# A graph convolution layer and two graph attention layers over 50000 edges

A Trainium2 kernel in raw Bass, and a series of changes to it. Each change is traced through the code, then its result is given.

The kernel places 50000 edges in order of destination, 416 steps of 128 slots, and keeps the 3125 node rows in `X` as 25 tiles of 128. A first layer adds up destination rows by source with one-hot matmuls into `SUP`; each of two attention layers then computes scores `SC` and `SELF`, takes a maximum per destination by segmented scans, exponentiates into `EX`, and sums weighted rows into `ACC`. For the scans, the tensor engine transposes `FW` through four `psum_f` banks, the scalar engine evacuates them to `D1`, the vector engine scans, and a second round of transposes brings the result back to `FW`. Within each `nc.Block()` the engines run their own programs, ordered against one another only by semaphores such as `masked`, `rows_ev`, `cols_ev`, `barred` and `shifted`. `D1` and `FW` are the two halves of `EX`, so the buffers of the scan are reused for the exponentials.

## The inputs

The reference program's inputs, by name, type and shape:

~~~text
x: float32 [3125, 256]
src: int32 [50000]
dst: int32 [50000]
edge_weight: float32 [50000]
L0_gnn_W: float32 [512, 256]
L0_gnn_b: float32 [256]
L1_gnn_Wl0: float32 [256, 256]
L1_gnn_Wr0: float32 [256, 256]
L1_gnn_att0: float32 [8, 32]
L1_gnn_b0: float32 [256]
L1_gnn_Wl1: float32 [256, 256]
L1_gnn_Wr1: float32 [256, 256]
L1_gnn_att1: float32 [8, 32]
L1_gnn_b1: float32 [256]
~~~

## The kernel

This version passes the check below. Parts that the changes do not touch are left out, as marked.

~~~python
import concourse.bass as bass
from concourse import mybir
from contextlib import ExitStack
FP32 = mybir.dt.float32
BF16 = mybir.dt.bfloat16
I32 = mybir.dt.int32
ALU = mybir.AluOpType
ACT = mybir.ActivationFunctionType
AX = mybir.AxisListType.X
P = 128
N, D, H, E = 3125, 256, 8, 50000
C = D // H
NT = -(-N // P)
NP = NT * P
TAIL = N - (NT - 1) * P
NB = -(-E // P)
EB = NB + 1
EP = EB * P
CHUNKS = P // H
NI = -(-(NB + NT - 1) // CHUNKS) * CHUNKS
RUN = NI // CHUNKS
G = 4
NG = NI // G
IR = NI // G
NJ = NT - 1
VS = EB // G + NJ
VD = NG + NJ
XW = D + H
RW = D + 2 * H
UW = D + 1
BIG = 1.0e30
NO_EDGE_DST = float(NP + 800)
NOWHERE = -5000.0
SKIP = 60000.0
PIECES = 5
SLOPE = 0.2
EPS = 1e-5
LAST_EDGES = E - (P - 1) * EB
# ... lines 39 to 45 left out
def back(it, par, k, ways):
    return (par - k) % ways, it + (par - k) // ways
def build(nc, x, src, dst, edge_weight, W0, b0, gat, out):
    top = ExitStack()
    def sb(name, shape, dt):
        return top.enter_context(nc.sbuf_tensor(name, shape, dt))
    def dram(name, shape, dt):
        return nc.dram_tensor(name, shape, dt)
# ... lines 54 to 61 left out
    def stage():
# ... lines 63 to 70 left out
        def sem(name):
            sems.append(nc.alloc_semaphore(name=f"s{k}_{name}"))
            return sems[-1]
        ps = lambda name, shape: ctx.enter_context(nc.psum_tensor(f"p{k}_{name}", shape, FP32))
        return ctx, sem, ps
    with top:
# ... lines 77 to 95 left out
        X = sb("X", [P, NT * D], FP32)
        Xv = X[:, :].rearrange("p (t d) -> p t d", d=D)
        gath = sb("gath", [P, 4 * G * RW], FP32)
        GATH = gath[:, :].rearrange("p (s g w) -> p s g w", s=4, g=G)
        node = sb("node", [P, 3 * NT * RW // 2], FP32)
        PARTS = node[:, :].bitcast(BF16).rearrange("p (k t w) -> p k t w", k=3, t=NT)
        ACC = node[:, 0:NT * RW].rearrange("p (t w) -> p t w", t=NT)
        SUP = node[:, 0:NT * D].rearrange("p (t d) -> p t d", t=NT)
        DSTM = sb("DSTM", [P, NI], FP32)
        WGT = sb("WGT", [P, NI], FP32)
        RESET = sb("RESET", [P, NI], FP32)
        MASK = sb("MASK", [P, NI], FP32)
        START = sb("START", [P, NI], FP32)
        SRCI = sb("SRCI", [P, NI], I32)
        POSI = sb("POSI", [P, NI], I32)
        JROW = sb("JROW", [1, NI + 2 * P], I32)
        FIRST = sb("FIRST", [P, 2, P], FP32)
        arena = sb("arena", [P, 5 * NI * H + 8], FP32)
        SC = arena[:, 0:NI * H]
        SELF = arena[:, NI * H:2 * NI * H]
        EX = arena[:, 2 * NI * H:4 * NI * H]
        RST = arena[:, 4 * NI * H:5 * NI * H + 1]
        D1 = EX[:, 0:NI * H]
        FW = EX[:, NI * H:2 * NI * H]
        LBC = sb("LBC", [P, 2, G * P], BF16)
        OHT = sb("OHT", [P, 2, G * P], BF16)
        OH = sb("OH", [P, 2, G, P], FP32)
        work = sb("work", [P, 4 * G * XW], FP32)
        Z = work[:, 0:2 * G * XW].rearrange("p (s w) -> p s w", s=2)
        T = work[:, 2 * G * XW:].rearrange("p (s w) -> p s w", s=2)
        GIDX = sb("GIDX", [P, 4, G], I32)
        ctx, sem, ps = stage()
        with ctx:
            M = node[:, 0:NT * EB]
            CUM = arena[:, 0:NT * EB]
# ... lines 131 to 133 left out
            WL = tmp_w[:, 2 * EB:3 * EB]
            SF = tmp_w[:, 3 * EB:4 * EB]
            DF = tmp_w[:, 4 * EB:5 * EB]
            PV = tmp_w[:, 5 * EB:6 * EB]
            BK = tmp_w[:, 6 * EB:7 * EB]
            POS = tmp_w[:, 7 * EB:8 * EB]
            JUNK = tmp_w[:, 8 * EB:9 * EB]
            small = ctx.enter_context(nc.sbuf_tensor("prep_small", [P, 400], FP32))
            PC = small[:, 0:1].bitcast(I32)
            RT = small[:, 8:8 + NT]
            CD = small[:, 40:40 + NT + NJ]
            OFF = small[:, 96:96 + NT]
            BI = small[:, 128:128 + 2 * NJ].bitcast(I32)
            BI2 = small[:, 176:176 + 2 * NJ].bitcast(I32)
            BND = small[:, 224:224 + 2 * NJ]
            VB = small[:, 344:344 + 2 * NJ]
            VBI = small[:, 176:176 + 2 * NJ].bitcast(I32)
            VBJ = small[:, 128:128 + 2 * NJ].bitcast(I32)
            JC = small[:, 280:280 + G + 2]
            JI = small[:, 296:296 + G + 2].bitcast(I32)
            BIX = small[:, 312:312 + G].bitcast(I32)
            BF = small[:, 320:320 + G]
# ... lines 156 to 158 left out
            LB16 = ctx.enter_context(nc.sbuf_tensor("loc16", [P, G, P], BF16))
            TI = FIRST[:, :, :].rearrange("p k v -> p (k v)").bitcast(I32)
# ... lines 161 to 170 left out
            with nc.Block() as block:
                @block.sync
                def _(sp):
# ... lines 174 to 183 left out
                    for arr, flat in ((SF, src_d), (DF, dst_d), (PV, prev_d), (WL, w_d)):
                        sp.dma_start(flat[:, :].rearrange("b q -> (b q)").rearrange("(p c) -> p c", c=EB), arr).then_inc(edges_stored, 16)
                    sp.dma_start(sup_d[E:E + P, :], arena[:, 0:UW]).then_inc(edges_stored, 16)
                    sp.dma_start(sup_d[E + P:EP, :], arena[0:EP - E - P, 0:UW]).then_inc(edges_stored, 16)
# ... lines 188 to 195 left out
                    sp.dma_start(JROW[0:1, :], step_d[:, :]).then_inc(steps_back, 16)
                    sp.dma_start(TI, step_d[:, NI:].broadcast_to([P, 2 * P])).then_inc(steps_back, 16)
                    sp.wait_ge(rows_ready, 1)
                    sp.dma_start(loc_d[:, :].rearrange("(g p) q -> p g q", p=IR), LB16[0:IR, :, :]).then_inc(loc_stored, 16)
# ... lines 200 to 202 left out
                def _(pool):
                    IMP = dict(allow_small_or_imprecise_dtypes=True)
# ... lines 205 to 224 left out
                def _(dve):
# ... lines 226 to 242 left out
                    Mv = M.rearrange("p (k c) -> p k c", c=EB)
                    link(dve.tensor_tensor(Mv, BK.unsqueeze(1).broadcast_to([P, NT, EB]),
                                           tile_no[:, :].unsqueeze(2).broadcast_to([P, NT, EB]), ALU.is_equal))
                    dve.wait_ge(edges_stored, 6 * 16)
                    link(dve.tensor_tensor_scan(CUM, ones[:, 0:1].broadcast_to([P, NT * EB]), M, 0.0, ALU.mult, ALU.add))
                    CUMv = CUM.rearrange("p (k c) -> p k c", c=EB)
                    ends = CUMv[:, :, EB - 1]
# ... lines 250 to 258 left out
                    for k in range(NT):
                        ins = dve.scalar_tensor_tensor(CUMv[:, k, :], CUMv[:, k, :], OFF[:, k:k + 1], Mv[:, k, :], ALU.add, ALU.mult)
                    link(ins)
                    dve.tensor_reduce(POS, CUM.rearrange("p (k c) -> p c k", c=EB), AX, ALU.add).then_inc(edges_ready, 1)
# ... lines 263 to 265 left out
                    BNDv = BND.rearrange("p (w j) -> p w j", w=2)
                    link(dve.tensor_tensor(BNDv, BNDv, tile_no[:, 1:NT].unsqueeze(1).broadcast_to([P, 2, NJ]), ALU.add))
                    for g in range(G):
                        link(dve.tensor_scalar(JUNK[:, 0:NJ], BND[:, NJ:2 * NJ], step_no[:, g:g + 1], 0.0,
# ... lines 270 to 278 left out
                    VBv = VB.rearrange("p (w j) -> p w j", w=2)
                    link(dve.tensor_tensor(VBv, VBv, tile_no[:, 1:NT].unsqueeze(1).broadcast_to([P, 2, NJ]), ALU.add))
                    for w in range(2):
                        link(dve.tensor_scalar(JUNK[:, 0:NJ], VB[:, w * NJ:(w + 1) * NJ], iota_p[:, 0:1], 0.0,
                                               ALU.is_le, ALU.add, accum_out=JC[:, G + w:G + w + 1]))
                    dve.tensor_copy(JI, JC).then_inc(steps_ready, 1)
                    link(dve.tensor_scalar(J128, JC[:, 0:G], float(P), None, ALU.mult))
                    dve.wait_ge(rows_in, 20 * 16)
                    for g in range(G):
                        ins = dve.tensor_scalar(LC[:, g, :], PD[:, g, :], J128[0:IR, g:g + 1], None, ALU.subtract)
                    link(ins)
                    link(dve.tensor_scalar(VAL, LC, 0.0, None, ALU.is_ge))
                    link(dve.scalar_tensor_tensor(VAL, LC, float(P), VAL, ALU.is_lt, ALU.mult))
                    link(dve.tensor_tensor(ST, PD, PV2, ALU.not_equal))
                    link(dve.tensor_tensor(ST, ST, VAL, ALU.mult))
                    dve.tensor_scalar(RS, ST, -BIG, None, ALU.mult)
                    dve.tensor_scalar(NS, ST, -1.0, BIG, ALU.add, ALU.mult)
                    dve.tensor_scalar(MK, VAL, -1.0, BIG, ALU.add, ALU.mult)
                    dve.scalar_tensor_tensor(PV2, PD, -NOWHERE, VAL, ALU.add, ALU.mult)
                    dve.tensor_scalar(PS, PS, float(NP - 1), None, ALU.min)
                    link(dve.scalar_tensor_tensor(PP, PP, -SKIP, VAL, ALU.add, ALU.mult))
                    dve.tensor_scalar(PP, PP, SKIP, None, ALU.add)
                    link(dve.tensor_scalar(PV2, PV2, NOWHERE, None, ALU.add))
                    dve.tensor_copy(LB16[0:IR, :, :], LC).then_inc(rows_ready, 1)
                    dve.wait_ge(rows_ready, 1)
                    for k, col in enumerate((DSTM, SRCI, POSI, WGT, RESET, MASK, START)):
                        dve.wait_ge(trans, k + 1)
                        dve.tensor_copy(col[:, :], psum_tr[k % 4][:, 0:NI]).then_inc(evac, 1)
                @block.tensor
                def _(pe):
                    pe.wait_ge(counts_ready, 1)
                    pe.matmul(psum_off[:, 0:NT], before[:, :], RT, start=True, stop=False)
                    pe.matmul(psum_off[:, 0:NT], ones[:, :], CD[:, 0:NT], start=False, stop=True)
                    pe.matmul(psum_bnd[:, 0:2 * NJ], ones[:, :], CD[:, 1:1 + 2 * NJ], start=True, stop=True).then_inc(sums_ready, 1)
                    pe.wait_ge(rows_ready, 1)
                    for k, row in enumerate((PV2, PS, PP, PW, RS, MK, NS)):
                        if k >= 4:
                            pe.wait_ge(evac, k - 3)
                        for g in range(G):
                            ins = pe.transpose(psum_tr[k % 4][:, g * IR:(g + 1) * IR], row[:, g, :], ident[0:IR, 0:IR])
                        ins.then_inc(trans, 1)
            with nc.Block() as block:
                scan_tr, scan_ev, ch2 = sem("scan_tr"), sem("scan_ev"), sem("ch2")
                res, high, rest, middle, rest2 = sem("res"), sem("high"), sem("rest"), sem("middle"), sem("rest2")
                RX = arena[:, 0:NI * H].rearrange("p (r k h) -> p r k h", r=RUN, k=CHUNKS)
                R1 = EX[:, 0:NT * D]
                R1v = R1.rearrange("p (t d) -> p t d", d=D)
                @block.tensor
                def _(pe):
                    pe.wait_ge(res, 1)
                    for r in range(RUN):
                        b = r // 4
                        if b >= 4 and r % 4 == 0:
                            pe.wait_ge(scan_ev, b - 3)
                        ins = pe.transpose(psum_tr[b % 4][:, (r % 4) * P:(r % 4 + 1) * P],
                                           arena[:, r * P:(r + 1) * P], ident[:, :])
                        if r % 4 == 3 or r == RUN - 1:
                            ins.then_inc(scan_tr, 1)
                @block.vector
                def _(dve):
                    link = Chain(dve, ch2)
                    dve.memset(RST[:, NI * H:], 0.0)
                    link(dve.tensor_copy(T[:, 0, 0:2 * P], TI))
                    link(dve.tensor_scalar(FIRST[:, :, :].rearrange("p k v -> p (k v)"), T[:, 0, 0:2 * P], float(P), None, ALU.mult))
                    dve.tensor_copy(RX, RESET[:, :].rearrange("p (k r) -> p r k", k=CHUNKS).unsqueeze(3).broadcast_to([P, RUN, CHUNKS, H])).then_inc(res, 1)
                    for k in range(PIECES):
                        dve.wait_ge(high, k + 1)
# ... lines 346 to 351 left out
                def _(pool):
                    for k in range(PIECES):
                        pool.wait_ge(middle, k + 1)
                        pool.tensor_tensor(R1v[:, piece(k)], R1v[:, piece(k)], PARTS[:, 1, piece(k), 0:D], ALU.subtract).then_inc(rest2, 1)
                @block.scalar
                def _(act):
                    act.wait_ge(x_loaded, 32)
                    for k in range(PIECES + 2):
                        if k < PIECES:
                            act.activation(PARTS[:, 0, piece(k), 0:D], Xv[:, piece(k)], ACT.Copy).then_inc(high, 1)
                        if 1 <= k <= PIECES:
                            act.wait_ge(rest, k)
                            act.activation(PARTS[:, 1, piece(k - 1), 0:D], R1v[:, piece(k - 1)], ACT.Copy).then_inc(middle, 1)
                        if k >= 2:
                            act.wait_ge(rest2, k - 1)
                            act.activation(PARTS[:, 2, piece(k - 2), 0:D], R1v[:, piece(k - 2)], ACT.Copy)
        ctx, sem, ps = stage()
        with ctx:
            U = gath[:, 0:4 * G * UW].rearrange("p (s g w) -> p s g w", s=4, g=G)
# ... lines 371 to 376 left out
            with nc.Block() as block:
# ... lines 378 to 382 left out
                def _(sp):
                    def body(it):
                        for s in range(4):
                            q = 4 * it + s
                            if it is not 0 or s > 1:
                                sp.wait_ge(hot_ready, q - 1)
                            sp.dma_start(LBC[:, s % 2, :], loc_d[bass.ds(G * q, G), :].rearrange("g q -> (g q)").rearrange("(a n) -> a n", a=1)
                                         .broadcast_to([P, G * P])).then_inc(loc_in[s % 2], 16)
                    quads(sp, body)
                @block.vector
# ... lines 393 to 434 left out
                def _(pool):
                    def body(it):
                        for s in range(4):
                            q = 4 * it + s
                            pool.wait_ge(u_ready, q + 1)
                            pool.nop(nofuse=True)
                            for g in range(G):
                                pool.indirect_dma_start(sup_d[:, :], bass.IndirectOffsetOnAxis(GIDX[:, s, g:g + 1], 0), U[:, s, g, :], None,
                                                        bounds_check=EP - 1, oob_is_err=False).then_inc(scattered[s], 16)
                    quads(pool, body)
                    for s in range(4):
                        pool.wait_ge(scattered[s], 64 * turns)
        ctx, sem, ps = stage()
        with ctx:
            U = gath[:, 0:4 * G * UW].rearrange("p (s g w) -> p s g w", s=4, g=G)
            LS = ctx.enter_context(nc.sbuf_tensor("src_local", [P, 2, G], FP32))
# ... lines 451 to 456 left out
            with nc.Block() as block:
# ... lines 458 to 466 left out
                def _(sp):
                    def one(v, s, turn, past):
                        j = sp.value_load(JROW[0:1, bass.ds(NI + v, 1)], min_val=0, max_val=NJ)
                        m = group_of(v - j, EB // G - 1)
                        if past == 4:
                            sp.wait_ge(sum_ready, v - 3)
                        sp.dma_start(U[:, s], sup_rows[bass.ds(m, 1)].rearrange("a p g w -> (a p) g w")).then_inc(rows_in[s], 16)
                    visits(sp, one)
                @block.gpsimd
                def _(pool):
                    pool.memset(SUP, 0.0).then_inc(cleared, 1)
                @block.vector
                def _(dve):
                    def hots(v, s, turn, past):
                        dve.wait_ge(rows_in[s], 16 * (turn + 1))
                        if past >= 2:
                            dve.wait_ge(sum_ready, v - 1)
                        dve.tensor_tensor(LS[:, s % 2, :], U[:, s, :, D], FIRST[:, 0, bass.ds(v, 1)].broadcast_to([P, G]), ALU.subtract).then_inc(loc_ready, 1)
                        dve.wait_ge(loc_ready, v + 1)
                        dve.tensor_tensor(OH[:, s % 2], iota_row[:, :].unsqueeze(1).broadcast_to([P, G, P]),
                                          LS[:, s % 2, :].unsqueeze(2).broadcast_to([P, G, P]), ALU.is_equal).then_inc(hot_ready, 1)
                    def add(v, s, past):
                        j = dve.value_load(JROW[0:1, bass.ds(NI + v, 1)], min_val=0, max_val=NJ)
                        dve.wait_ge(sum_ready, v + 1)
                        if past:
                            dve.wait_ge(added, v)
                        dve.tensor_tensor(SUP[:, bass.ds(j, 1), :], SUP[:, bass.ds(j, 1), :], sums[s][:, 0:D].unsqueeze(1), ALU.add).then_inc(added, 1)
                    def one(v, s, turn, past):
                        hots(v, s, turn, past)
# ... lines 496 to 503 left out
                def _(pe):
                    def one(v, s, turn, past):
                        pe.wait_ge(hot_ready, v + 1)
                        if past == 4:
                            pe.wait_ge(added, v - 3)
                        for g in range(G):
                            ins = pe.matmul(sums[s][:, 0:D], OH[:, s % 2, g, :], U[:, s, g, 0:D], start=(g == 0), stop=(g == G - 1))
                        ins.then_inc(sum_ready, 1)
                    visits(pe, one)
        WB = sb("WB", [P, 4 * D], FP32)
        VEC = sb("VEC", [P, 3, D], FP32)
        STATS = sb("STATS", [P, NT, 8], FP32)
        MOM = sb("MOM", [P, NT, 2], FP32)
        RSTD = sb("RSTD", [P, NT, 2], FP32)
# ... lines 518 to 528 left out
        def past(t, k):
            return not isinstance(t, int) or t >= k
        XS = gath[:, 0:8 * D].rearrange("p (s w) -> p s w", s=4)
        XT = gath[:, 8 * D:12 * D].rearrange("p (s w) -> p s w", s=2)
# ... lines 533 to 548 left out
        with ctx:
# ... lines 550 to 554 left out
            O = work[:, 0:2 * D].rearrange("p (s d) -> p s d", s=2)
            with nc.Block() as block:
                @block.sync
                def _(sp):
                    sp.dma_start(WB[:, :].rearrange("p (k n) -> p k n", k=4), W0.rearrange("(k p) n -> p k n", p=P)).then_inc(w_in, 16)
                    sp.dma_start(VEC[:, 0, :], b0.rearrange("(a n) -> a n", a=1).broadcast_to([P, D])).then_inc(w_in, 16)
                    sp.wait_ge(normed, PIECES)
                    sp.dma_start(x1_d[:, :].rearrange("(t p) d -> p t d", p=P), Xv).then_inc(stored, 16)
                    sp.wait_ge(stored, 16)
                @block.gpsimd
                def _(pool):
                    pool.memset(gath[:, 12 * D:], 0.0)
                    def one(t, s, turn):
                        if past(t, 4):
                            pool.wait_ge(transposed, t - 3)
                        pool.tensor_copy(XS[:, s, 0:D].unsqueeze(1), Xv[:, bass.ds(t, 1), :])
                        pool.tensor_copy(XS[:, s, D:2 * D].unsqueeze(1), SUP[:, bass.ds(t, 1), :]).then_inc(copied, 1)
                    lagged(pool, one, 0)
                @block.scalar
                def _(act):
                    def one(t, s, turn):
                        act.wait_ge(transposed, t + 1)
                        if past(t, 2):
                            act.wait_ge(product, t - 1)
                        act.activation(XT[:, s % 2, :], psum_t[s % 2][:, :], ACT.Copy).then_inc(evacuated, 1)
                    lagged(act, one, 0)
                    act.wait_ge(moments, 1)
                    act.activation(RSTD[:, :, 0], MOM[:, :, 1], ACT.Sqrt).then_inc(rooted, 1)
# ... lines 583 to 605 left out
                def _(dve):
                    dve.wait_ge(w_in, 32)
                    def one(q, s, turn):
                        s = s % 2
                        link = Chain(dve, chain, 2 * q)
                        dve.wait_ge(product, q + 1)
                        link(dve.tensor_tensor(O[:, s, :], psum_o[s][:, 0:D], VEC[:, 0, :], ALU.add))
                        dve.wait_ge(transposed, q + 1)
                        link(dve.scalar_tensor_tensor(Xv[:, bass.ds(q, 1), :], O[:, s, :].unsqueeze(1), 0.0, Xv[:, bass.ds(q, 1), :], ALU.max, ALU.add))
                    lagged(dve, one, 0)
                    layernorm(dve, moments, rooted, chain, 2 * NT, normed)
        for layer, (Wl, Wr, att, bias) in enumerate(gat):
            ctx, sem, ps = stage()
            with ctx:
# ... lines 620 to 628 left out
                LR = part(0, 8 * RW).rearrange("p (s k w) -> p s k w", s=4, k=2)
                RES = part(8 * RW, 4 * RW).rearrange("p (s w) -> p s w", s=4)
                LIN = part(12 * RW, 2 * D).rearrange("p (k w) -> p k w", k=2)
                ZR = part(12 * RW + 2 * D, 2 * D).rearrange("p (s w) -> p s w", s=2)
                S8 = part(12 * RW + 4 * D, 2 * H).rearrange("p (k w) -> p k w", k=2)
                STEPS = 2
                with nc.Block() as block:
                    @block.sync
                    def _(sp):
                        WBv = WB[:, :].rearrange("p (k n) -> p k n", k=2)
                        sp.dma_start(WBv[:, :, 0:D], Wl.rearrange("(k p) n -> p k n", p=P)).then_inc(w_in, 16)
                        sp.dma_start(WBv[:, :, D:2 * D], Wr.rearrange("(k p) n -> p k n", p=P)).then_inc(w_in, 16)
                        sp.dma_start(VEC[:, 0, :], bias.rearrange("(a n) -> a n", a=1).broadcast_to([P, D])).then_inc(w_in, 16)
                        sp.dma_start(VEC[:, 2, :], att.rearrange("h c -> (h c)").rearrange("(a n) -> a n", a=1).broadcast_to([P, D])).then_inc(w_in, 16)
                        def one(t, s, turn):
                            sp.wait_ge(chain, STEPS * (t + 1))
# ... lines 645 to 649 left out
                    def _(pool):
                        def copy(t, s):
                            if past(t, 4):
                                pool.wait_ge(transposed, t - 3)
                            pool.tensor_copy(XS[:, s, 0:D].unsqueeze(1), Xv[:, bass.ds(t, 1), :]).then_inc(copied, 1)
                        def one(t, s, turn):
                            if exists(t, 3):
# ... lines 657 to 671 left out
                    def _(act):
# ... lines 673 to 677 left out
                        def one(t, s, turn):
# ... lines 679 to 686 left out
                            if exists(t, -4):
                                act.wait_ge(rest2, t - 3)
                                act.activation(PARTS[:, 2, bass.ds(t - 4, 1), :], RES[:, s, :].unsqueeze(1), ACT.Copy).then_inc(low, 1)
                            if exists(t, -3):
                                act.wait_ge(rest, t - 2)
                                act.activation(PARTS[:, 1, bass.ds(t - 3, 1), :], RES[:, (s - 3) % 4, :].unsqueeze(1), ACT.Copy).then_inc(middle, 1)
                            if exists(t, -2):
                                act.wait_ge(chain, STEPS * t)
                                act.activation(PARTS[:, 0, bass.ds(t - 2, 1), :], LR[:, (s - 2) % 4, 1, :].unsqueeze(1), ACT.Copy).then_inc(high, 1)
                        evacuate(0, 0)
                        lagged(act, one, 4)
# ... lines 698 to 720 left out
                    def _(dve):
                        dve.wait_ge(w_in, 64)
                        dve.tensor_scalar(VEC[:, 1, :], VEC[:, 2, :], SLOPE, None, ALU.mult).then_inc(att_ready, 1)
                        dve.wait_ge(att_ready, 1)
                        dve.tensor_scalar(VEC[:, 2, :], VEC[:, 2, :], 1.0 - SLOPE, None, ALU.mult).then_inc(att_ready, 1)
                        dve.wait_ge(att_ready, 2)
                        def one(t, s, turn):
# ... lines 728 to 746 left out
            with ctx:
# ... lines 748 to 755 left out
                with nc.Block() as block:
# ... lines 757 to 761 left out
                    def _(pool):
                        def body(it):
                            for s in range(4):
                                q = 4 * it + s
                                pool.wait_ge(idx_ready, q + 1)
                                pool.nop(nofuse=True)
                                for g in range(G):
                                    pool.indirect_dma_start(GATH[:, s, g, 0:XW], None, tab_d[:, :],
                                                            bass.IndirectOffsetOnAxis(GIDX[:, s, g:g + 1], 0)).then_inc(gathered[s], 16)
                        quads(pool, body)
                    @block.sync
                    def _(sp):
# ... lines 774 to 776 left out
                        def body(it):
                            for s in range(4):
# ... lines 779 to 781 left out
                                sp.dma_start(LBC[:, s % 2, :], loc_d[bass.ds(G * q, G), :].rearrange("g q -> (g q)")
                                             .rearrange("(a n) -> a n", a=1).broadcast_to([P, G * P])).then_inc(loc_in[s % 2], 16)
                                if not (it is 0 and s < 2):
                                    ps_, turn = back(it, s, 2, 4)
# ... lines 786 to 807 left out
                    def _(dve):
# ... lines 809 to 821 left out
                        def score(q, s2):
                            dve.wait_ge(relu_ready, 2 * q + 2)
                            TR = Tv[:, s2, :, :, 0:C]
                            dve.tensor_tensor(TR, TR, VEC[:, 2, :].rearrange("p (h c) -> p h c", h=H).unsqueeze(1).broadcast_to([P, G, H, C]),
                                              ALU.mult).then_inc(weighted, 1)
                            dve.wait_ge(weighted, q + 1)
                            dve.tensor_reduce(SC[:, bass.ds(G * H * q, G * H)], T[:, s2, :].rearrange("p (g c) -> p g c", c=C + 1),
# ... lines 829 to 869 left out
            with ctx:
                psum_f = [ps(f"f{k}", [P, 512]) for k in range(4)]
                BANKS = -(-RUN // 4)
                HALF = BANKS // 2 * 4
                W = NI * H
                SM = ctx.enter_context(nc.sbuf_tensor(f"summary{layer}", [P, 8], FP32))
                CR = ctx.enter_context(nc.sbuf_tensor(f"carries{layer}", [P, 2], FP32))
                KH = ctx.enter_context(nc.sbuf_tensor(f"by_head{layer}", [H, 10, CHUNKS], FP32))
                F2 = gath[:, 0:W]
                masked, to_rows, rows_ev, chain, summary, sum_in, carried, back_ready, to_cols, cols_ev, shifted = (
                    sem("masked"), sem("to_rows"), sem("rows_ev"), sem("chain"), sem("summary"), sem("sum_in"), sem("carried"),
                    sem("back_ready"), sem("to_cols"), sem("cols_ev"), sem("shifted"))
                carry_s, barred = sem("carry_s"), sem("barred")
                def krh(a):
                    return a.rearrange("p (k r h) -> p k r h", k=CHUNKS, r=RUN)
# ... lines 885 to 888 left out
                with nc.Block() as block:
                    @block.vector
                    def _(dve):
                        link = Chain(dve, chain)
                        for r in (slice(0, HALF), slice(HALF, RUN)):
                            FWr = rkh(FW)[:, :, r]
                            link(dve.tensor_tensor(FWr, krh(SC)[:, :, r], krh(SELF)[:, :, r], ALU.max))
                            dve.tensor_tensor(FWr, FWr, krh1(MASK[:, :])[:, :, r].unsqueeze(3).broadcast_to([P, CHUNKS, FWr.shape[2], H]),
                                              ALU.add).then_inc(masked, 1)
                        dve.tensor_copy(SM[:, 4:5], RST[:, 0:1])
                        link(dve.tensor_reduce(SM[:, 1:2], RST[:, 0:W], AX, ALU.min))
                        link(dve.tensor_reduce(SM[:, 3:4], RST[:, 1:W], AX, ALU.min))
                        link(dve.memset(KH[:, :, :], -BIG))
                        dve.wait_ge(rows_ev, BANKS)
                        link(dve.tensor_tensor_scan(FW, RST[:, 0:W], D1, -BIG, ALU.add, ALU.max))
                        link(dve.tensor_copy(SM[:, 0:1], FW[:, W - 1:W]))
                        link(dve.tensor_tensor_scan(F2[:, ::-1], RST[:, 1:W + 1][:, ::-1], FW[:, ::-1], -BIG, ALU.add, ALU.max))
                        dve.tensor_copy(SM[:, 2:3], F2[:, 0:1]).then_inc(summary, 1)
                        dve.wait_ge(sum_in, 5 * 16)
                        last, low, first, low1, reset = [KH[:, k, :] for k in range(5)]
                        run, left, right, t0, t1 = [KH[:, k, :] for k in range(5, 10)]
                        K1 = CHUNKS - 1
                        link(dve.tensor_tensor_scan(run, low, last, -BIG, ALU.add, ALU.max))
                        link(dve.tensor_copy(left[:, 1:], run[:, 0:K1]))
                        link(dve.tensor_tensor(t0[:, 0:K1], low1[:, 0:K1], reset[:, 1:], ALU.add))
                        link(dve.tensor_tensor_scan(t1[:, ::-1], t0[:, ::-1], first[:, ::-1], -BIG, ALU.add, ALU.max))
                        link(dve.tensor_tensor(right[:, 0:K1], t1[:, 1:], reset[:, 1:], ALU.add))
                        dve.tensor_copy(t0, right).then_inc(carried, 1)
                        dve.wait_ge(back_ready, 2 * 16)
                        link(dve.tensor_tensor_scan(F2, RST[:, 0:W], D1, CR[:, 0:1], ALU.add, ALU.max))
                        dve.tensor_tensor_scan(D1[:, ::-1], RST[:, 1:W + 1][:, ::-1], F2[:, ::-1], CR[:, 1:2], ALU.add, ALU.max).then_inc(masked, 1)
                        dve.wait_ge(cols_ev, BANKS)
                        for k, arr in enumerate((SC, SELF)):
                            dve.wait_ge(barred, k + 1)
                            dve.tensor_tensor(krh(arr), krh(arr), rkh(FW), ALU.subtract).then_inc(shifted, 1)
                    @block.gpsimd
                    def _(pool):
                        pool.memset(ACC, 0.0)
                        pool.wait_ge(masked, 2)
                        for arr, add in ((SC, MASK), (SELF, START)):
                            arr3 = arr.rearrange("p (i h) -> p i h", h=H)
                            pool.tensor_tensor(arr3, arr3, add[:, :].unsqueeze(2).broadcast_to([P, NI, H]), ALU.add).then_inc(barred, 1)
                    @block.tensor
                    def _(pe):
                        for r in range(RUN):
                            b = r // 4
                            if r in (0, HALF):
                                pe.wait_ge(masked, 1 + (r > 0))
                            if b >= 4 and r % 4 == 0:
                                pe.wait_ge(rows_ev, b - 3)
                            ins = pe.transpose(psum_f[b % 4][:, (r % 4) * P:(r % 4 + 1) * P], FW[:, r * P:(r + 1) * P], ident[:, :])
                            if r % 4 == 3 or r == RUN - 1:
                                ins.then_inc(to_rows, 1)
                        pe.wait_ge(masked, 3)
                        pe.wait_ge(rows_ev, BANKS)
                        for r in range(RUN):
                            b = r // 4
                            if b >= 4 and r % 4 == 0:
                                pe.wait_ge(cols_ev, b - 3)
                            ins = pe.transpose(psum_f[b % 4][:, (r % 4) * P:(r % 4 + 1) * P], D1[:, r * P:(r + 1) * P], ident[:, :])
                            if r % 4 == 3 or r == RUN - 1:
                                ins.then_inc(to_cols, 1)
                    @block.scalar
                    def _(act):
                        for dst_buf, full, done in ((D1, to_rows, rows_ev), (FW, to_cols, cols_ev)):
                            for b in range(BANKS):
                                n = min(4, RUN - 4 * b) * P
                                act.wait_ge(full, b + 1)
                                act.activation(dst_buf[:, b * 4 * P:b * 4 * P + n], psum_f[b % 4][:, 0:n], ACT.Copy).then_inc(done, 1)
                        EXv = EX.rearrange("p (i w) -> p i w", w=2 * H)
                        act.wait_ge(shifted, 2)
                        for k, arr in enumerate((SC, SELF)):
                            act.activation(EXv[:, :, k * H:(k + 1) * H], arr.rearrange("p (i h) -> p i h", h=H), ACT.Exp)
                    @block.sync
                    def _(sp):
                        SLOW = dict(allow_slow_non_contiguous=True)
                        sp.wait_ge(summary, 1)
                        sp.dma_start(sum_d[:, :], SM[:, 0:5]).then_inc(carry_s, 16)
                        sp.wait_ge(carry_s, 16)
                        for k in range(5):
                            sp.dma_start(KH[:, k, :], sum_d[:, k].rearrange("(k h) -> h k", h=H), **SLOW).then_inc(sum_in, 16)
                        sp.wait_ge(carried, 1)
                        for k in range(2):
                            sp.dma_start(carry_d[k, :].rearrange("(k h) -> h k", h=H), KH[:, 6 + k, :], **SLOW).then_inc(carry_s, 16)
                        sp.wait_ge(carry_s, 48)
                        for k in range(2):
                            sp.dma_start(CR[:, k:k + 1], carry_d[k, :].rearrange("(p a) -> p a", a=1), **SLOW).then_inc(back_ready, 16)
                        sp.wait_ge(back_ready, 32)
            ctx, sem, ps = stage()
            with ctx:
                sums = [ps(f"sums{k}", [P, 512]) for k in range(4)]
                rows_in = [sem(f"rows_in{k}") for k in range(4)]
                LS = ctx.enter_context(nc.sbuf_tensor(f"dst_local{layer}", [P, 2, G], FP32))
                LD = ctx.enter_context(nc.sbuf_tensor(f"dst_visit{layer}", [P, 4, G], FP32))
# ... lines 983 to 987 left out
                PG = 2
                EXv = EX.rearrange("p (i w) -> p i w", w=2 * H)
                with nc.Block() as block:
# ... lines 991 to 997 left out
                    def weigh(eng, s, g0, g1):
                        V = GATH[:, s, g0:g1, 0:D].rearrange("p g (h c) -> p g h c", h=H)
                        return eng.tensor_tensor(V, V, GATH[:, s, g0:g1, D:D + H].unsqueeze(3).broadcast_to([P, g1 - g0, H, C]), ALU.mult)
                    @block.sync
                    def _(sp):
                        def body(it):
                            for s in range(4):
                                v = 4 * it + s
                                j, q = visit(sp, v)
                                if it is not 0:
                                    sp.wait_ge(sum_ready, v - 3)
                                sp.dma_start(GATH[:, s].rearrange("p g w -> p (g w)"), spill_d[bass.ds(q, 1), :, :].rearrange("a p w -> (a p) w")).then_inc(rows_in[s], 16)
                        quads(sp, body)
                    @block.gpsimd
                    def _(pool):
                        def body(it):
                            for s in range(4):
                                pool.wait_ge(appended, 4 * it + s + 1)
                                weigh(pool, s, 0, PG).then_inc(weighted, 1)
                        quads(pool, body)
                    @block.scalar
                    def _(act):
                        def body(it):
                            for s in range(4):
                                v = 4 * it + s
                                j, q = visit(act, v)
                                if it is not 0:
                                    act.wait_ge(loc_ready, v - 3)
                                act.activation(LD[:, s, :], DSTM[:, bass.ds(G * q, G)], ACT.Copy).then_inc(dst_ready, 1)
                                act.wait_ge(rows_in[s], 16 * (it + 1))
                                act.activation(GATH[:, s, :, D:RW], EXv[:, bass.ds(G * q, G), :], ACT.Copy).then_inc(appended, 1)
                        quads(act, body)
# ... lines 1030 to 1044 left out
                    def _(dve):
                        def hots(v, s, it, first):
# ... lines 1047 to 1054 left out
                            dve.tensor_tensor(OH[:, s % 2], iota_row[:, :].unsqueeze(1).broadcast_to([P, G, P]),
                                              LS[:, s % 2, :].unsqueeze(2).broadcast_to([P, G, P]), ALU.is_equal).then_inc(hot_ready, 1)
                        def add(v, s, first):
                            j = dve.value_load(JROW[0:1, bass.ds(NI + P + v, 1)], min_val=0, max_val=NJ)
                            dve.wait_ge(sum_ready, v + 1)
                            if not first:
                                dve.wait_ge(added, v)
                            dve.tensor_tensor(ACC[:, bass.ds(j, 1), :], ACC[:, bass.ds(j, 1), :], sums[s][:, 0:RW].unsqueeze(1), ALU.add).then_inc(added, 1)
                        def body(it):
                            for s in range(4):
# ... lines 1065 to 1072 left out
            with ctx:
                XL = EX[:, 0:NT * D].rearrange("p (t d) -> p t d", d=D)
                SW = work[:, 0:NT * H].rearrange("p (t h) -> p t h", h=H)
                DN = work[:, NT * H:2 * NT * H].rearrange("p (t h) -> p t h", h=H)
# ... lines 1077 to 1082 left out
                with nc.Block() as block:
                    @block.sync
                    def _(sp):
                        for k in range(PIECES):
                            sp.dma_start(XL[:, piece(k)], tab_d[:, 0:D].rearrange("(t p) d -> p t d", p=P)[:, piece(k)]).then_inc(rows_in[k], 16)
                    @block.gpsimd
                    def _(pool):
                        pool.wait_ge(chain, 2)
                        for k in range(PIECES):
                            pool.wait_ge(rows_in[k], 16)
                            pool.tensor_tensor(split(XL[:, piece(k)]), split(XL[:, piece(k)]), by_head(SW[:, piece(k)]), ALU.mult).then_inc(own_ready, 1)
                        for k in range(PIECES):
                            pool.wait_ge(gelu_ready, k + 1)
                            pool.tensor_tensor(Xv[:, piece(k)], Xv[:, piece(k)], XL[:, piece(k)], ALU.add)
                    @block.vector
                    def _(dve):
# ... lines 1099 to 1104 left out
                        for k in range(PIECES):
                            Y = XL[:, piece(k)]
                            dve.wait_ge(own_ready, k + 1)
                            link(dve.tensor_tensor(Y, Y, ACC[:, piece(k), 0:D], ALU.add))
                            link(dve.tensor_tensor(split(Y), split(Y), by_head(DN[:, piece(k)]), ALU.mult))
                            dve.tensor_tensor(Y, Y, VEC[:, 0, :].unsqueeze(1).broadcast_to([P, NT // PIECES, D]), ALU.add).then_inc(gelu_in, 1)
                    @block.scalar
                    def _(act):
                        for k in range(PIECES):
                            act.wait_ge(gelu_in, k + 1)
                            act.activation(XL[:, piece(k)], XL[:, piece(k)], ACT.Gelu).then_inc(gelu_ready, 1)
# ... lines 1116 to 1122 left out
                def _(sp):
                    for k in range(PIECES):
                        sp.dma_start(X1[:, piece(k)], x1_d[:, :].rearrange("(t p) d -> p t d", p=P)[:, piece(k)]).then_inc(rows_in[k], 16)
                    for k in range(PIECES):
                        sp.wait_ge(normed, k + 1)
                        t0, t1 = k * (NT // PIECES), min((k + 1) * (NT // PIECES), NT - 1)
                        sp.dma_start(out[t0 * P:t1 * P, :].rearrange("(t p) d -> p t d", p=P), Xv[:, t0:t1, :]).then_inc(stored, 16)
                    sp.dma_start(out[(NT - 1) * P:N, :], Xv[0:TAIL, NT - 1, :]).then_inc(stored, 16)
                    sp.wait_ge(stored, 16 * (PIECES + 1))
                @block.vector
                def _(dve):
                    link = Chain(dve, chain)
                    for k in range(PIECES):
                        dve.wait_ge(rows_in[k], 16)
                        link(dve.tensor_tensor(Xv[:, piece(k)], Xv[:, piece(k)], X1[:, piece(k)], ALU.add))
                    layernorm(dve, moments, rooted, chain, link.n, normed)
                @block.scalar
                def _(act):
                    act.wait_ge(moments, 1)
                    act.activation(RSTD[:, :, 0], MOM[:, :, 1], ACT.Sqrt).then_inc(rooted, 1)
_INS = ['x', 'src', 'dst', 'edge_weight', 'L0_gnn_W', 'L0_gnn_b', 'L1_gnn_Wl0', 'L1_gnn_Wr0', 'L1_gnn_att0', 'L1_gnn_b0',
        'L1_gnn_Wl1', 'L1_gnn_Wr1', 'L1_gnn_att1', 'L1_gnn_b1']
def kernel(**inputs):
# ... lines 1146 to 1150 left out
    for name in _INS:
        a = np.ascontiguousarray(inputs[name])
        arrays[f"in_{name}"] = a
        ins.append(nc.dram_tensor(f"in_{name}", a.shape, mybir.dt.from_np(a.dtype), kind="ExternalInput").ap())
    out = nc.dram_tensor("out_0", (N, D), FP32, kind="ExternalOutput").ap()
# ... lines 1156 to 1160 left out
~~~

## The check

Each version is built for the chip and then run in the instruction-level simulator with its race detector on. The run must end, and the outputs must be finite and agree with the reference within bounds. A version can fail by a data race (a PSUM bank conflict among them), a semaphore race, a deadlock, NaN or inf, wrong values, a read of memory that it has not written, or a refusal by the build. The simulator fills memory that was never written with NaN and refuses most reads of bytes that still belong to an earlier tile.

## Change 1, to the kernel above

~~~diff
--- before.py
+++ after.py
@@ -956,8 +956,8 @@
                                 act.wait_ge(full, b + 1)
                                 act.activation(dst_buf[:, b * 4 * P:b * 4 * P + n], psum_f[b % 4][:, 0:n], ACT.Copy).then_inc(done, 1)
                         EXv = EX.rearrange("p (i w) -> p i w", w=2 * H)
-                        act.wait_ge(shifted, 2)
                         for k, arr in enumerate((SC, SELF)):
+                            act.wait_ge(shifted, k + 1)
                             act.activation(EXv[:, :, k * H:(k + 1) * H], arr.rearrange("p (i h) -> p i h", h=H), ACT.Exp)
                     @block.sync
                     def _(sp):
~~~

The change replaces the scalar engine's single wait for `shifted` to reach 2 with a wait inside the loop, so the first `Exp` no longer waits for the subtraction from `SELF`. Two things are to be checked: whether `SC` holds its final values once `shifted` reaches 1, and whether no byte of `EX` that the first `Exp` writes is still to be read by the vector engine through `FW`.

The vector loop `for k, arr in enumerate((SC, SELF)):` subtracts from `SC` first, and that subtraction raises `shifted` when it completes. Gpsimd's addition of `MASK` to `SC` comes before it, through `dve.wait_ge(barred, k + 1)`. The first of the two increments therefore belongs to `SC`, which is final when `shifted` is 1. This place holds.

`NI * H` is 416 × 8 = 3328, so `EX` has 6656 columns: `D1` is 0 to 3327 and `FW` is 3328 to 6655. `EXv` cuts `EX` into 416 groups of 16, and the `Exp` with k = 0 writes the first 8 columns of every group. Group 208 starts at 208 × 16 = 3328, so groups 208 to 415 put 1664 columns into `FW`.

The subtraction for `SELF` reads all of `FW` through `rkh(FW)`, and its end is the second increment. `act.wait_ge(shifted, k + 1)` passes the first `Exp` on the first increment, and no other wait holds it. It can overwrite half of `FW` with that read still open, which is a data race.

Verdict: it fails with a data race.

Result: the version failed with a data race.

~~~text
RaceCondition: Single-core race (core 0)
WRITE(arena) without proper synchronization with prior op READ(arena) which is DVE instruction #1549, but this WRITE is only synchronized with DVE instructions through #1548.
Prior Instruction I-5371 : DVE TensorTensor wait:S[s7_barred]>=2 out=[dt.float32@arena_set+3328:[[16648, 128], [1, 3328]]] in=[dt.float32@arena_set+3328:[[16648, 128], [1, 3328]], dt.float32@arena_set+9984:[[16648, 128], [8, 16], [128, 26], [1, 8]]] op=AluOpType.subtract  update:S[s7_shifted]++1
Current Instruction I-5473 : ACT Activation wait:S[s7_shifted]>=1 out=[dt.float32@arena_set+6656:[[16648, 128], [16, 416], [1, 8]]] in=[dt.float32@arena_set:[[16648, 128], [1, 3328]], 0, 1, 0] func=ActivationFunctionType.Exp 
~~~

## Change 2, to the kernel above

~~~diff
--- before.py
+++ after.py
@@ -939,7 +939,7 @@
                             ins = pe.transpose(psum_f[b % 4][:, (r % 4) * P:(r % 4 + 1) * P], FW[:, r * P:(r + 1) * P], ident[:, :])
                             if r % 4 == 3 or r == RUN - 1:
                                 ins.then_inc(to_rows, 1)
-                        pe.wait_ge(masked, 3)
+                        pe.wait_ge(masked, 2)
                         pe.wait_ge(rows_ev, BANKS)
                         for r in range(RUN):
                             b = r // 4
~~~

The change lowers the tensor engine's wait on `masked` from 3 to 2 before the second round of transposes, which reads `D1`. Two things are to be checked: whether every `psum_f` bank has been evacuated before the second round writes it, and whether the reversed `tensor_tensor_scan` into `D1` is ordered before the transposes that read `D1`.

`BANKS` is 7 and `psum_f` has four banks. The scalar engine raises `rows_ev` once for each of its seven copies into `D1`, and `pe.wait_ge(rows_ev, BANKS)` asks for all seven. Every bank has been evacuated when the second round begins.

`masked` rises three times: once for each half of `FW`, then with the reversed scan into `D1`. The tensor engine already waited for 2 at r = `HALF` = 12, so the new wait is met on arrival and nothing places the transposes after that scan. This is a fault, but the scan stands behind `sum_in` at 80 and `back_ready` at 32, so another collision is met first.

At `rows_ev` = 7 the vector engine starts `link(dve.tensor_tensor_scan(FW, RST[:, 0:W], D1, -BIG, ALU.add, ALU.max))`, which writes all 3328 columns of `FW`. The same count releases the transposes. Four of them raise `to_cols` to 1, and the scalar engine copies `psum_f[0]` into columns 0 to 511 of `FW`. No semaphore joins scan and copy, so two engines write the same bytes unordered: a data race.

Verdict: it fails with a data race.

Result: the version failed with a data race.

~~~text
RaceCondition: Single-core race (core 0)
WRITE(arena) without proper synchronization with prior op WRITE(arena) which is Activation instruction #1006, but this WRITE is only synchronized with Activation instructions through #1005.
Prior Instruction I-5459 : ACT Activation wait:S[s7_to_cols]>=1 out=[dt.float32@arena_set+9984:[[16648, 128], [1, 512]]] in=[dt.float32@p7_f0_set:[[512, 128], [1, 512]], 0, 1, 0] func=ActivationFunctionType.Copy  update:S[s7_cols_ev]++1
[cut]
~~~

## Change 3, to the kernel above

~~~diff
--- before.py
+++ after.py
@@ -311,7 +311,7 @@
                     pe.matmul(psum_off[:, 0:NT], ones[:, :], CD[:, 0:NT], start=False, stop=True)
                     pe.matmul(psum_bnd[:, 0:2 * NJ], ones[:, :], CD[:, 1:1 + 2 * NJ], start=True, stop=True).then_inc(sums_ready, 1)
                     pe.wait_ge(rows_ready, 1)
-                    for k, row in enumerate((PV2, PS, PP, PW, RS, MK, NS)):
+                    for k, row in enumerate((PV2, PS, PP, PW, RS, MK, ST)):
                         if k >= 4:
                             pe.wait_ge(evac, k - 3)
                         for g in range(G):
~~~

The change makes the last of the seven transposed rows `ST` instead of `NS`, so the copy into `START` now takes its values from `ST`. Two things are to be checked: whether `ST` is complete and unchanged when `rows_ready` lets `pe.transpose` read it, and whether the values that reach `START` are those that the gpsimd addition to `SELF` needs.

`link(dve.tensor_tensor(ST, ST, VAL, ALU.mult))` completes `ST`. The printed lines from there to `rows_ready` only read it, for `RS` and `NS`, and write other names. The tensor engine waits for `rows_ready` before any transpose. Row k = 6 reuses `psum_tr[2]` after `pe.wait_ge(evac, k - 3)` has counted three evacuations, so row 2 has left it. `ST` arrives complete and unchanged.

`ST` is a comparison times `VAL`, so it is 1 at a marked slot and 0 elsewhere. `NS` is (`ST` − 1) × `BIG`, which is 0 and −1.0e30. `START` now receives 1 and 0, and gpsimd adds that to `SELF` before the subtraction of `FW` and the `Exp`.

A slot that is not marked should give the exponential of about −1.0e30, which is 0. It now gives exp(`SELF` − `FW`), a real weight, and a marked slot gives e times its proper weight. These weights are copied into `GATH[:, s, :, D:RW]` and reach the last columns of `ACC`. The self term is counted at extra slots, and with `FW` the maximum per destination the exponents stay small, so the output is finite but wrong.

Verdict: it gives wrong values.

Result: the version gave wrong values.

~~~text
output 0 (3125, 256): relative error 1.938e-01 (under 2e-2 is asked for); farthest at (2632, 74): 4.5706281661987305 for 2.8825390338897705
~~~

## Change 4, to the kernel above

~~~diff
--- before.py
+++ after.py
@@ -924,16 +924,11 @@
                     @block.gpsimd
                     def _(pool):
                         pool.memset(ACC, 0.0)
-                        pool.wait_ge(masked, 2)
-                        for arr, add in ((SC, MASK), (SELF, START)):
-                            arr3 = arr.rearrange("p (i h) -> p i h", h=H)
-                            pool.tensor_tensor(arr3, arr3, add[:, :].unsqueeze(2).broadcast_to([P, NI, H]), ALU.add).then_inc(barred, 1)
                     @block.tensor
                     def _(pe):
+                        pe.wait_ge(masked, 1)
                         for r in range(RUN):
                             b = r // 4
-                            if r in (0, HALF):
-                                pe.wait_ge(masked, 1 + (r > 0))
                             if b >= 4 and r % 4 == 0:
                                 pe.wait_ge(rows_ev, b - 3)
                             ins = pe.transpose(psum_f[b % 4][:, (r % 4) * P:(r % 4 + 1) * P], FW[:, r * P:(r + 1) * P], ident[:, :])
~~~

The change removes gpsimd's additions of `MASK` to `SC` and `START` to `SELF` with their `barred` increments, and gives the first transposes one wait for `masked` to reach 1. Two things are to be checked: whether the columns of `FW` from `HALF` on are written before the tensor engine transposes them, and whether `barred` still reaches the counts that the vector engine waits for.

The vector loop writes `FW` in two slices, r = 0 to 11 and r = 12 to 25, since `HALF` is 7 // 2 × 4 = 12. Each slice takes a `max` and then an addition of `MASK` that raises `masked`, so `masked` = 1 covers only the first slice. The tensor engine's sole wait before its loop is now `pe.wait_ge(masked, 1)`. At r = 12 it transposes `FW[:, r * P:(r + 1) * P]`, columns 1536 to 1663, which the second slice's `max` writes. The first `rows_ev` wait comes at r = 16, and it counts scalar copies. Nothing orders this read after that write, so it is a data race.

`barred` was raised twice, by the two gpsimd additions that the diff removes. Gpsimd's program here is now only `pool.memset(ACC, 0.0)`. The vector engine still has `dve.wait_ge(barred, k + 1)` for counts 1 and 2, so it would stop there with `barred` at 0. That wait stands behind `dve.wait_ge(cols_ev, BANKS)`, after both rounds of transposes, while the read at r = 12 belongs to the first round. The race is met first.

Verdict: it fails with a data race.

Result: the version failed with a data race.

~~~text
RaceCondition: Single-core race (core 0)
READ(arena) without proper synchronization with prior op WRITE(arena) which is DVE instruction #1530, but this READ is only synchronized with DVE instructions through #1529.
Prior Instruction I-5333 : DVE TensorTensor out=[dt.float32@arena_set+11520:[[16648, 128], [8, 16], [128, 14], [1, 8]]] in=[dt.float32@arena_set+96:[[16648, 128], [208, 16], [1, 112]], dt.float32@arena_set+3424:[[16648, 128], [208, 16], [1, 112]]] op=AluOpType.max  update:S[s7_chain]++1
Current Instruction I-5390 :  PE Matmult out=[dt.float32@p7_f3_set:[[512, 128], [1, 128]]] in=[dt.float32@ident_set:[[128, 128], [1, 128]], dt.float32@arena_set+11520:[[16648, 128], [1, 128]]] start_tensor_calc=True stop_tensor_calc=True is_transpose=True tile_size=(128, 128) tile_position=(0, 0) 
~~~
